# A change to a kernel

A Trainium2 kernel in Tile for eight cores. Each change is traced through the code before it is run; then its result is given, and at the end why.

## The inputs

From the reference program:

~~~python
kernel_name = 'mk_sandwich_d1_jaxref_r8_d74506'
~~~

The reference program's inputs, by name, type and shape, before any split over the cores:

~~~text
L0_attn_x: bfloat16 [16, 256, 128]
L0_attn_w_qkv: bfloat16 [384, 128]
L0_attn_b_qkv: bfloat16 [384]
L0_attn_w_o: bfloat16 [128, 128]
L0_attn_b_o: bfloat16 [128]
L0_ffn_Wqkv: bfloat16 [384, 128]
L0_ffn_bqkv: bfloat16 [384]
L0_ffn_Wo: bfloat16 [128, 128]
L0_ffn_bo: bfloat16 [128]
L0_ffn_g1: bfloat16 [128]
L0_ffn_be1: bfloat16 [128]
L0_ffn_g2: bfloat16 [128]
L0_ffn_be2: bfloat16 [128]
L0_ffn_Wg: bfloat16 [8, 128]
L0_ffn_W1: bfloat16 [8, 128, 512]
L0_ffn_b1: bfloat16 [8, 512]
L0_ffn_W2: bfloat16 [8, 512, 128]
L0_ffn_b2: bfloat16 [8, 128]
~~~

## The kernel

This version passes the check below.

~~~python
from contextlib import ExitStack
import ml_dtypes
import numpy as np
import concourse.bass as bass
import concourse.tile as tile
from concourse import mybir
from concourse.kernels.custom_comms.mesh import tile_mesh_allgather_device, tile_mesh_alltoall_device
F32 = mybir.dt.float32
BF16 = mybir.dt.bfloat16
F16 = mybir.dt.float16
ALU = mybir.AluOpType
AF = mybir.ActivationFunctionType
AX = mybir.AxisListType
EPS = 1e-5
GROUPS = [list(range(8))]
LN_EXP_SET = 6
CAP = 64
def input_shard_spec():
    return {"L0_attn_x": (("core_a", "core_b", "hbm"), None, None)}
def _consts():
    p = np.arange(128)
    eye = np.eye(128)
    pos = p % 8
    bf = np.zeros((128, 7, 128), np.float32)
    bf[:, 0] = eye
    bf[:, 1] = eye - 1.0 / 128
    bf[:, 2] = p[:, None] < p[None, :]
    bf[:, 3] = 1.0
    for r in range(8):
        bf[r, 4] = pos == r
        bf[r, 5] = -30000.0 * (pos != r)
    blk = np.zeros((128, 8, 64), np.float32)
    for r in range(8):
        blk[r, r] = 1.0
    for e in range(2):
        bf[e, 6, 64 * e : 64 * e + 64] = 1.0
    base = np.zeros((128, 2, 8), np.float32)
    base[0] = float(CAP) * np.arange(8)
    bf = np.concatenate([bf.reshape(128, -1), blk.reshape(128, -1), base.reshape(128, -1)], 1)
    f32 = np.zeros((128, 128 + 4 + 4 + 16 + 16), np.float32)
    f32[:, 0:128] = eye - 1.0 / 128
    for k in range(4):
        f32[:, 128 + k] = (p % 32) // 8 == k
        f32[:, 132 + k] = p + 128 * k
    f32[:, 136:152] = np.tile(float(CAP) * np.arange(8), 2)[None, :]
    f32[:, 152:168] = np.tile(8.0 - np.arange(8), 2)[None, :]
    h = np.zeros((128, 512 + 256), np.float16)
    h[:, :512] = np.arange(512)[None, :]
    h[:, 512:640] = eye
    h[:, 640:768] = 1.0
    return bf.astype(ml_dtypes.bfloat16), f32, h
def kernel(tc: tile.TileContext, ins: dict, outs: list) -> None:
    nc = tc.nc
    out = outs[0]
    x = ins["L0_attn_x"]
    cb_np, cf_np, ch_np = _consts()
    cb_d = nc.inline_tensor(cb_np, name="cb")
    cf_d = nc.inline_tensor(cf_np, name="cf")
    ch_d = nc.inline_tensor(ch_np, name="ch")
    V, A, G, T = nc.vector, nc.scalar, nc.gpsimd, nc.tensor
    with (
        tc.tile_pool(name="const", bufs=1) as cp,
        tc.tile_pool(name="work", bufs=1) as wk,
        tc.tile_pool(name="rot", bufs=3) as rot,
        tc.tile_pool(name="psa", bufs=2, space=bass.MemoryType.PSUM) as psa,
        tc.tile_pool(name="psp", bufs=1, space=bass.MemoryType.PSUM) as psp,
        ExitStack() as st1,
    ):
        A.add_instruction(
            mybir.InstLoadActFuncSet(
                name=nc.get_next_instruction_name(), engine=mybir.EngineType.Activation,
                act_func_set_id=LN_EXP_SET, ins=[], outs=[],
            )
        )
        psb = st1.enter_context(tc.tile_pool(name="psb", bufs=2, space=bass.MemoryType.PSUM))
        def acc(dt=F32, n=512):
            return psa.tile([128, n], dt, name="acc", tag="acc")
        def bank(which, dt=F32, n=512):
            return psp.tile([128, n], dt, name=which, tag=which)
        def wt(shape, dt, name):
            return wk.tile(shape, dt, name=name)
        x0 = wt([128, 4, 128], BF16, "x0")
        nc.sync.dma_start(out=x0[:].rearrange("p b d -> p (b d)"), in_=x[:, :, :].rearrange("s (n b) d -> (s n) (b d)", b=4))
        cb = cp.tile([128, cb_np.shape[1]], BF16, name="cb")
        nc.scalar.dma_start(out=cb[:, 0:256], in_=cb_d[:, 0:256])
        ident, cen, tri, ones_b, mskl, mskr = (cb[:, 128 * k : 128 * k + 128] for k in range(6))
        blk = cb[:, 896 : 896 + 512]
        base16 = cb[:, 1408:1424]
        blkT = cb[:, 768:896]
        wq1 = cp.tile([128, 3, 128], BF16, name="wq1")
        nc.scalar.dma_start(out=wq1[:], in_=ins["L0_attn_w_qkv"][:, :].rearrange("(t p) d -> p t d", p=128))
        brow = cp.tile([12, 128], BF16, name="brow")
        nc.sync.dma_start(out=brow[0:3, :], in_=ins["L0_attn_b_qkv"][:].rearrange("(t p) -> t p", p=128))
        cf = cp.tile([128, cf_np.shape[1]], F32, name="cf")
        G.dma_start(out=cf[:, 128:], in_=cf_d[:, 128:])
        wo1 = cp.tile([128, 128], BF16, name="wo1")
        nc.scalar.dma_start(out=wo1[:], in_=ins["L0_attn_w_o"][:, :])
        nc.sync.dma_start(out=brow[3:6, :], in_=ins["L0_ffn_bqkv"][:].rearrange("(t p) -> t p", p=128))
        wq2 = cp.tile([128, 3, 128], BF16, name="wq2")
        G.dma_start(out=wq2[:], in_=ins["L0_ffn_Wqkv"][:, :].rearrange("(t p) d -> p t d", p=128))
        wo2 = cp.tile([128, 128], BF16, name="wo2")
        G.dma_start(out=wo2[:], in_=ins["L0_ffn_Wo"][:, :])
        wg = cp.tile([8, 128], BF16, name="wg")
        G.dma_start(out=wg[:], in_=ins["L0_ffn_Wg"][:, :])
        G.dma_start(out=cf[:, 0:128], in_=cf_d[:, 0:128])
        for k, nm in enumerate(("L0_attn_b_o", "L0_ffn_bo", "L0_ffn_g1", "L0_ffn_be1")):
            nc.sync.dma_start(out=brow[6 + k : 7 + k, :], in_=ins[nm][:].unsqueeze(0))
        nc.sync.dma_start(out=cb[:, 256:], in_=cb_d[:, 256:])
        gb = cp.tile([128, 4, 128], BF16, name="gb")
        for k, nm in enumerate(("L0_ffn_g1", "L0_ffn_be1", "L0_ffn_g2", "L0_ffn_be2")):
            nc.sync.dma_start(out=gb[:, k, :], in_=ins[nm][:].partition_broadcast(128))
        ch = cp.tile([128, ch_np.shape[1]], F16, name="ch")
        nc.sync.dma_start(out=ch[:], in_=ch_d[:, :])
        iota, ident16, ones16 = ch[:, 0:512], ch[:, 512:640], ch[:, 640:768]
        b1p = cp.tile([128, 4, 128], BF16, name="b1p")
        G.memset(b1p[:], 0.0)
        nc.sync.dma_start(out=b1p[0:8, :, :], in_=ins["L0_ffn_b1"][:, :].rearrange("(k e) (c f) -> (e c) k f", e=2, c=4))
        b2p = cp.tile([128, 4, 128], BF16, name="b2p")
        G.memset(b2p[:], 0.0)
        nc.sync.dma_start(out=b2p[0:2, :, :], in_=ins["L0_ffn_b2"][:, :].rearrange("(k e) d -> e k d", e=2))
        w1 = cp.tile([128, 8, 512], BF16, name="w1")
        nc.sync.dma_start(out=w1[:], in_=ins["L0_ffn_W1"][:, :, :].rearrange("e d f -> d e f"))
        w2 = cp.tile([128, 32, 128], BF16, name="w2")
        nc.sync.dma_start(out=w2[:], in_=ins["L0_ffn_W2"][:, :, :].rearrange("e (c p) d -> p (e c) d", p=128))
        epsc = cp.tile([128, 1], F32, name="epsc")
        V.memset(epsc[:], EPS)
        def moments(src, n, name):
            st = wt([128, n, 6], F32, name + "_st")
            mv = wt([128, n, 2], F32, name + "_mv")
            for b in range(n):
                V.bn_stats(out=st[:, b, :], in_=src[:, b, :])
            for b in range(n):
                V.bn_aggr(out=mv[:, b, :], in_=st[:, b, :])
            return mv
        def rstd(mv, n, name):
            ln = wt([128, n], F32, name + "_ln")
            rs = wt([128, n], F32, name + "_rs")
            A.activation(out=ln[:], in_=mv[:, :, 1], func=AF.Ln, bias=epsc[:])
            A.activation(out=rs[:], in_=ln[:], func=AF.Exp, scale=-0.5)
            return rs
        def stats(src, n, name):
            mv = moments(src, n, name)
            return mv, rstd(mv, n, name)
        def norm(eng, dst, src, mv, rs, b):
            eng.tensor_scalar(
                out=dst, in0=src, scalar1=mv[:, b, 0:1], scalar2=rs[:, b : b + 1], op0=ALU.subtract, op1=ALU.mult
            )
        turn = iter(range(100))
        def crit(dt=F32, n=512):
            return bank("po%d" % (next(turn) % 2), dt, n)
        a32 = wt([128, 4, 128], F32, "a32")
        a16 = wt([128, 4, 128], BF16, "a16")
        alo = wt([128, 4, 128], BF16, "alo")
        def cpt(shape, dt, name):
            return cp.tile(shape, dt, name=name)
        bc, bcb = cpt([128, 12], F32, "bc"), cpt([128, 12], BF16, "bcb")
        wo1T, wq2T, wo2T = cpt([128, 128], BF16, "wo1T"), cpt([128, 3, 128], BF16, "wq2T"), cpt([128, 128], BF16, "wo2T")
        wgT, wgp, bo2c = cpt([128, 8], BF16, "wgT"), cpt([128, 8], F32, "wgp"), cpt([128, 1], F32, "bo2c")
        bo1p, bo2p = cpt([128, 128], BF16, "bo1p"), cpt([128, 128], BF16, "bo2p")
        gch, gcl, goh, gol = (cpt([128, 8], BF16, n) for n in ("gch", "gcl", "goh", "gol"))
        colb, lc = cpt([128, 2, 128], BF16, "colb"), cpt([128, 8], F32, "lc")
        G.memset(bo1p[:], 0.0)
        G.memset(bo2p[:], 0.0)
        def prep():
            pb = acc(BF16, 1024)
            T.transpose(pb[:, 0:12], brow[:], ident[0:12, 0:12])
            pw = acc()
            T.matmul(pw[:, 0:128], lhsT=wo1[:], rhs=cen, start=True, stop=True)
            A.copy(out=bc[:, 0:10], in_=pb[:, 0:10])
            A.copy(out=bcb[:, 0:10], in_=pb[:, 0:10])
            A.copy(out=wo1T[:], in_=pw[:, 0:128])
            yield
            pw = acc()
            T.matmul(pw[0:1, 0:128], lhsT=bcb[:, 2:3], rhs=wo1T[:], start=True, stop=False)
            T.matmul(pw[0:1, 0:128], lhsT=bcb[:, 6:7], rhs=cen, start=False, stop=True)
            A.copy(out=bo1p[0:1, :], in_=pw[0:1, 0:128])
            yield
            pt = acc(BF16, 1024)
            for t in range(3):
                T.transpose(pt[:, 128 * t : 128 * t + 128], wq2[:, t, :], ident)
            V.tensor_copy(out=wq2T[:].rearrange("p t e -> p (t e)"), in_=pt[:, 0:384])
            yield
            pb = acc(BF16, 1024)
            T.transpose(pb[:, 0:128], wo2[:], ident)
            T.transpose(pb[:, 128:136], wg[:], ident[0:8, 0:8])
            V.tensor_copy(out=wo2T[:], in_=pb[:, 0:128])
            V.tensor_copy(out=wgT[:], in_=pb[:, 128:136])
            V.tensor_scalar(out=wgp[:], in0=pb[:, 128:136], scalar1=bc[:, 8:9], scalar2=None, op0=ALU.mult)
            V.tensor_copy(out=colb[:, 1, :], in_=bc[:, 9:10].to_broadcast([128, 128]))
            yield
            pw = acc()
            T.matmul(pw[:, 0:8], lhsT=cf[:, 0:128], rhs=wgp[:], start=True, stop=True)
            V.tensor_copy(out=gch[:], in_=pw[:, 0:8])
            V.tensor_tensor(out=gcl[:], in0=pw[:, 0:8], in1=gch[:], op=ALU.subtract)
            yield
            pw = acc()
            T.matmul(pw[0:1, 0:128], lhsT=bcb[:, 5:6], rhs=wo2T[:], start=True, stop=False)
            T.matmul(pw[0:1, 0:128], lhsT=bcb[:, 7:8], rhs=ident, start=False, stop=True)
            V.tensor_copy(out=bo2p[0:1, :], in_=pw[0:1, 0:128])
            pw = acc()
            T.matmul(pw[:, 0:1], lhsT=wo2T[:], rhs=bcb[:, 5:6], start=True, stop=True)
            V.tensor_tensor(out=bo2c[:], in0=pw[:, 0:1], in1=bc[:, 7:8], op=ALU.add)
            V.tensor_copy(out=colb[:, 0, :], in_=bo2c[:].to_broadcast([128, 128]))
            yield
            pw = acc()
            T.matmul(pw[:, 0:8], lhsT=wo2[:], rhs=gch[:], start=True, stop=False)
            T.matmul(pw[:, 0:8], lhsT=wo2[:], rhs=gcl[:], start=False, stop=True)
            V.tensor_copy(out=goh[:], in_=pw[:, 0:8])
            V.tensor_tensor(out=gol[:], in0=pw[:, 0:8], in1=goh[:], op=ALU.subtract)
            pw = acc()
            T.matmul(pw[:, 0:8], lhsT=colb[:, 1, :], rhs=wgT[:], start=True, stop=True)
            V.tensor_copy(out=lc[:], in_=pw[:, 0:8])
            yield
        kT = wt([128, 512], BF16, "kT")
        qb = wt([128, 512], BF16, "qb")
        q4 = wt([128, 4, 512], BF16, "q4")
        vA = wt([128, 4, 16, 9], BF16, "vA")
        G.memset(vA[:, :, :, 8:9], 1.0)
        aT3 = wt([128, 2, 4, 64], BF16, "aT")
        aT = aT3[:].rearrange("p s b t -> p (s b t)")
        wq1T = cp.tile([128, 3, 128], BF16, name="wq1T")
        bc1 = cp.tile([128, 3], F32, name="bc1")
        pieces = prep()
        pqk = {}
        def masked_q(cs):
            for k in range(4):
                V.tensor_scalar(out=q4[:, k, cs], in0=qb[:, cs], scalar1=cf[:, 128 + k : 129 + k], scalar2=None, op0=ALU.mult)
        def qk(s, pq, pk):
            cs = slice(256 * s, 256 * s + 256)
            T.matmul(pq[:, 0:256], lhsT=wq1T[:, 0, :], rhs=aT[:, cs], start=True, stop=True)
            T.matmul(pk[:, 0:256], lhsT=wq1T[:, 1, :], rhs=aT[:, cs], start=True, stop=True)
            A.activation(out=kT[:, cs], in_=pk[:, 0:256], func=AF.Identity, bias=bc1[:, 1:2])
            V.tensor_scalar(out=qb[:, cs], in0=pq[:, 0:256], scalar1=bc1[:, 0:1], scalar2=None, op0=ALU.add)
        def values(s):
            pv = acc()
            for m in range(2):
                t = 2 * s + m
                T.matmul(pv[:, 128 * m : 128 * m + 128], lhsT=aT[:, 128 * t : 128 * t + 128], rhs=wq1T[:, 2, :], start=True, stop=True)
            V.tensor_copy(out=vA[:, 2 * s : 2 * s + 2, :, 0:8], in_=pv[:, 0:256].rearrange("p (t h c) -> p t h c", t=2, h=16))
        def setup():
            pt = crit(BF16, 1024)
            for t in range(3):
                T.transpose(pt[:, 128 * t : 128 * t + 128], wq1[:, t, :], ident)
            mv, rs = stats(x0, 4, "ln0")
            A.copy(out=wq1T[:].rearrange("p t e -> p (t e)"), in_=pt[:, 0:384])
            pb = acc(BF16, 1024)
            T.transpose(pb[:, 0:3], brow[0:3, :], ident[0:3, 0:3])
            A.copy(out=bc1[:], in_=pb[:, 0:3])
            for b in range(4):
                norm(V, a16[:, b, :], x0[:, b, :], mv, rs, b)
            pt = crit(BF16, 1024)
            for b in range(4):
                T.transpose(pt[:, 128 * b : 128 * b + 128], a16[:, b, :], ident)
            for s in range(2):
                (V.tensor_copy if s == 0 else A.copy)(
                    out=aT3[:, s], in_=pt[:, 0:512].rearrange("p (b s n) -> p s b n", b=4, s=2)[:, s],
                )
            next(pieces)
            big = [psb.tile([128, 1024], F32, name="pqk", tag="big") for _ in range(2)]
            qk(0, big[0], big[1])
            masked_q(slice(0, 128))
            qk(1, crit(), crit())
            values(0)
            scores(0)
            scores(1)
            next(pieces)
            masked_q(slice(256, 384))
            values(1)
            return mv, rs
        SC1 = float(1.0 / np.sqrt(np.float32(128)))
        SC2 = float(1.0 / np.sqrt(32.0))
        sct = {}
        steps = [(s, ip, m) for s in range(2) for ip in range(2) for m in range(2)]
        def scores(n):
            g, (s, ip, m) = n // 8, steps[n % 8]
            sc = sct[n] = psb.tile([128, 1024], F32, name="sc", tag="big")
            for i2 in range(2):
                i = 2 * ip + i2
                T.matmul(
                    sc[:, 512 * i2 : 512 * i2 + 512].rearrange("p (j l) -> p j l", j=4),
                    lhsT=kT[32 * i : 32 * i + 32, 256 * s + 128 * m : 256 * s + 128 * m + 128],
                    rhs=q4[32 * i : 32 * i + 32, :, 256 * s + 128 * g : 256 * s + 128 * g + 128],
                    start=True, stop=True, tile_position=(32 * i, 0),
                )
        hTs, pos = {}, {}
        def heads(g, s):
            po = pos.pop((g, s))
            pov = po[:, 0:144].rearrange("p (h c) -> p h c", h=16)
            rc = wt([128, 16], F32, "rc%d%d" % (g, s))
            V.reciprocal(out=rc[:], in_=pov[:, :, 8])
            hd = wt([128, 16, 8], BF16, "hd%d%d" % (g, s))
            V.tensor_tensor(out=hd[:], in0=pov[:, :, 0:8], in1=rc[:].unsqueeze(2).to_broadcast([128, 16, 8]), op=ALU.mult)
            return hd
        def turn_heads(g, s, hd):
            pt = acc(BF16, 1024)
            T.transpose(pt[:, 0:128], hd[:].rearrange("p h c -> p (h c)"), ident)
            V.tensor_copy(
                out=hTs[g][:].rearrange("p (b s n) -> p s b n", b=2, s=2)[:, s],
                in_=pt[:, 0:128].rearrange("p (b n) -> p b n", b=2),
            )
        def step(n, mid=None):
            g, (s, ip, m) = n // 8, steps[n % 8]
            if n % 8 == 0:
                hTs[g] = wt([128, 256], BF16, "hT%d" % g)
            if (ip, m) == (0, 0):
                pos[g, s] = bank("po%d" % s)
            e = rot.tile([128, 8, 128], BF16, name="ex", tag="ex")
            A.activation(out=e[:].rearrange("p j l -> p (j l)"), in_=sct.pop(n)[:], func=AF.Exp, scale=SC1)
            if n + 2 < 16:
                scores(n + 2)
            if mid:
                mid()
            pov = pos[g, s][:, 0:144].rearrange("p (h c) -> p h c", h=16)
            for ij in range(8):
                h = 8 * ip + ij
                T.matmul(
                    pov[:, h, :], lhsT=e[:, ij, :], rhs=vA[:, 2 * s + m, h, :],
                    start=(ip == 0 and m == 0 and ij == 0), stop=(m == 1), skip_group_check=True,
                )
        prs, x1ss, lns = {}, {}, {}
        def residual(g, part):
            if part == 0:
                prs[g] = acc() if g == 0 else bank("po0")
            kw = dict(start=part == 0, stop=False, skip_group_check=True)
            prv = prs[g][:, 0:256].rearrange("p (b d) -> p b d", b=2)
            bs = slice(2 * g, 2 * g + 2)
            if part == 0:
                T.matmul(prv, lhsT=ident, rhs=a16[:, bs, :], **kw)
            elif part == 1:
                T.matmul(prv, lhsT=ident, rhs=alo[:, bs, :], **kw)
            else:
                T.matmul(prv, lhsT=ones_b, rhs=bo1p[:].unsqueeze(1).to_broadcast([128, 2, 128]), **kw)
        def project(g):
            prv = prs[g][:, 0:256].rearrange("p (b d) -> p b d", b=2)
            for b in range(2):
                T.matmul(
                    prv[:, b, :], lhsT=hTs[g][:, 128 * b : 128 * b + 128], rhs=wo1T[:], start=False, stop=True, skip_group_check=True
                )
            lns[g] = moments(prv, 2, "ln1%d" % g)
        def finish1(g):
            prv = prs[g][:, 0:256].rearrange("p (b d) -> p b d", b=2)
            rs = rstd(lns[g], 2, "ln1%d" % g)
            x1s = x1ss[g] = wt([128, 2, 128], F32, "x1s%d" % g)
            for b in range(2):
                V.scalar_tensor_tensor(
                    out=x1s[:, b, :], in0=prv[:, b, :], scalar=rs[:, b : b + 1], in1=x0[:, 2 * g + b, :], op0=ALU.mult, op1=ALU.add
                )
        def exchange(g, x1s):
            x1 = wt([128, 2, 128], F32, "x1%d" % g)
            tile_mesh_alltoall_device(
                tc, x1[:].rearrange("p b d -> p (b d)"), x1s[:].rearrange("p b d -> p (b d)"),
                pattern="R (s a S) f -> S (R s a) f", sizes={"S": 8, "R": 8, "s": 2, "a": 8}, replica_groups=GROUPS,
            )
            return x1
        g1b, be1b, g2b, be2b = (gb[:, k, :] for k in range(4))
        q2s, v2s = [], []
        for g in range(2):
            q2 = wt([128, 4, 256], BF16, "q2%d" % g)
            G.memset(q2[:], 0.0)
            v2 = wt([128, 2, 4, 33], BF16, "v2%d" % g)
            G.memset(v2[:, :, :, 32:33], 1.0)
            q2s.append(q2)
            v2s.append(v2)
        x1 = [None, None]
        ET = mybir.EngineType
        with tc.manual_schedule(engines={ET.PE, ET.Activation, ET.DVE}):
            mv, rs = setup()
            for b in range(4):
                norm(G, a32[:, b, :], x0[:, b, :], mv, rs, b)
                G.tensor_tensor(out=alo[:, b, :], in0=a32[:, b, :], in1=a16[:, b, :], op=ALU.subtract)
            hd = {}
            mids = {
                4: lambda: turn_heads(0, 0, hd[0]),
                8: lambda: turn_heads(0, 1, hd[1]),
                9: lambda: project(0),
                12: lambda: turn_heads(1, 0, hd[2]),
            }
            for n in range(16):
                step(n, mids.get(n))
                if n % 4 == 3:
                    hd[n // 4] = heads(n // 8, n // 4 % 2)
                if n < 2:
                    masked_q(slice(256 * n + 128, 256 * n + 256))
                if n < 5:
                    next(pieces, None)
                if n in (5, 6, 7):
                    residual(0, n - 5)
                elif n == 11:
                    finish1(0)
                    x1[0] = exchange(0, x1ss[0])
                elif n in (13, 14, 15):
                    residual(1, n - 13)
            turn_heads(1, 1, hd[3])
            project(1)
            finish1(1)
            x1[1] = exchange(1, x1ss[1])
        st1.close()
        psc = st1.enter_context(tc.tile_pool(name="psc", bufs=4, space=bass.MemoryType.PSUM))
        def layer2(g, x1):
            N = lambda nm: "%s%d" % (nm, g)
            def bk(tag, dt=F32, n=512):
                if g == 1:
                    return psc.tile([128, n], dt, name="cc", tag="cc")
                return acc(dt, n) if tag == "acc" else bank(tag, dt, n)
            ev = V.tensor_copy if g == 0 else A.copy
            mv, rs = stats(x1, 2, N("ln2"))
            c16 = wt([128, 2, 128], BF16, N("c16"))
            c32 = wt([128, 2, 128], F32, N("c32"))
            clo = wt([128, 2, 128], BF16, N("clo"))
            for b in range(2):
                norm(V, c16[:, b, :], x1[:, b, :], mv, rs, b)
            for b in range(2):
                norm(G, c32[:, b, :], x1[:, b, :], mv, rs, b)
                G.tensor_tensor(out=clo[:, b, :], in0=c32[:, b, :], in1=c16[:, b, :], op=ALU.subtract)
            pt = bk("acc", BF16, 1024)
            for b in range(2):
                T.transpose(pt[:, 128 * b : 128 * b + 128], c16[:, b, :], ident)
            cT = wt([128, 256], BF16, N("cT"))
            ev(out=cT[:], in_=pt[:, 0:256])
            pq = bk("acc")
            T.matmul(pq[:, 0:256], lhsT=wq2T[:, 0, :], rhs=cT[:], start=True, stop=True)
            pk = bk("acc")
            T.matmul(pk[:, 0:256], lhsT=wq2T[:, 1, :], rhs=cT[:], start=True, stop=True)
            q2, v2 = q2s[g], v2s[g]
            k2 = wt([128, 256], BF16, N("k2"))
            if g == 1:
                A.activation(out=k2[:], in_=pk[:, 0:256], func=AF.Identity, bias=bc[:, 4:5])
            else:
                V.tensor_scalar(out=k2[:], in0=pk[:, 0:256], scalar1=bc[:, 4:5], scalar2=None, op0=ALU.add)
            for h in range(4):
                ps = slice(32 * h, 32 * h + 32)
                if h == 3:
                    A.activation(out=q2[ps, h, :], in_=pq[ps, 0:256], func=AF.Identity, bias=bc[ps, 3:4])
                else:
                    V.tensor_scalar(out=q2[ps, h, :], in0=pq[ps, 0:256], scalar1=bc[ps, 3:4], scalar2=None, op0=ALU.add)
            pv = bk("acc")
            for b in range(2):
                T.matmul(pv[:, 128 * b : 128 * b + 128], lhsT=cT[:, 128 * b : 128 * b + 128], rhs=wq2T[:, 2, :], start=True, stop=True)
            ev(out=v2[:, :, :, 0:32], in_=pv[:, 0:256].rearrange("p (t h c) -> p t h c", t=2, h=4))
            po = bk("po1")
            pov = po[:, 0:264].rearrange("p (b h c) -> p b h c", b=2, h=4)
            h2 = wt([128, 2, 128], BF16, N("h2"))
            scs = []
            for b in range(2):
                sc = bk("acc")
                scs.append(sc)
                scv = sc[:].rearrange("p (h q) -> p h q", h=4)
                T.matmul(scv, lhsT=mskl, rhs=mskr.unsqueeze(1).to_broadcast([128, 4, 128]), start=True, stop=False)
                T.matmul(scv, lhsT=k2[:, 128 * b : 128 * b + 128], rhs=q2[:, :, 128 * b : 128 * b + 128], start=False, stop=True)
            for b in range(2):
                e = rot.tile([128, 4, 128], BF16, name="e2", tag="e2")
                A.activation(out=e[:].rearrange("p h q -> p (h q)"), in_=scs[b][:], func=AF.Exp, scale=SC2)
                for h in range(4):
                    T.matmul(
                        pov[:, b, h, :], lhsT=e[:, h, :], rhs=v2[:, b, h, :],
                        start=(b == 0 and h == 0), stop=True, skip_group_check=True,
                    )
            rc = wt([128, 2, 4], F32, N("rc2"))
            V.reciprocal(out=rc[:], in_=pov[:, :, :, 32])
            V.tensor_tensor(
                out=h2[:].rearrange("p b (h c) -> p b h c", h=4), in0=pov[:, :, :, 0:32],
                in1=rc[:].unsqueeze(3).to_broadcast([128, 2, 4, 32]), op=ALU.mult,
            )
            pt = bk("acc", BF16, 1024)
            for b in range(2):
                T.transpose(pt[:, 128 * b : 128 * b + 128], clo[:, b, :], ident)
            cTl = wt([128, 256], BF16, N("cTl"))
            ev(out=cTl[:], in_=pt[:, 0:256])
            pr = bk("po0")
            prv = pr[:, 0:256].rearrange("p (b d) -> p b d", b=2)
            for b in range(2):
                T.matmul(prv[:, b, :], lhsT=ident, rhs=c16[:, b, :], start=(b == 0), stop=False, skip_group_check=True)
                T.matmul(prv[:, b, :], lhsT=ident, rhs=clo[:, b, :], start=False, stop=False, skip_group_check=True)
                T.matmul(prv[:, b, :], lhsT=ones_b, rhs=bo2p[:], start=False, stop=False, skip_group_check=True)
            h2T = wt([128, 2, 128], BF16, N("h2T"))
            pt = bk("acc", BF16, 1024)
            for b in range(2):
                T.transpose(pt[:, 128 * b : 128 * b + 128], h2[:, b, :], ident)
            ev(out=h2T[:].rearrange("p b d -> p (b d)"), in_=pt[:, 0:256])
            for b in range(2):
                T.matmul(prv[:, b, :], lhsT=h2T[:, b, :], rhs=wo2T[:], start=False, stop=True, skip_group_check=True)
            pg = bk("po1")
            pgv = pg[:, 0:16].rearrange("p (b e) -> p b e", b=2)
            for b in range(2):
                bs = slice(128 * b, 128 * b + 128)
                kw = dict(skip_group_check=True)
                T.matmul(pgv[:, b, :], lhsT=cT[:, bs], rhs=gch[:], start=(b == 0), stop=False, **kw)
                T.matmul(pgv[:, b, :], lhsT=cT[:, bs], rhs=gcl[:], start=False, stop=False, **kw)
                T.matmul(pgv[:, b, :], lhsT=cTl[:, bs], rhs=gch[:], start=False, stop=False, **kw)
                T.matmul(pgv[:, b, :], lhsT=colb[:, 0, :], rhs=gch[:], start=False, stop=False, **kw)
                T.matmul(pgv[:, b, :], lhsT=h2T[:, b, :], rhs=goh[:], start=False, stop=False, **kw)
                T.matmul(pgv[:, b, :], lhsT=h2T[:, b, :], rhs=gol[:], start=False, stop=True, **kw)
            mv, rs = stats(prv, 2, N("ln3"))
            u = wt([128, 2, 128], F32, N("u"))
            y16 = wt([128, 2, 128], BF16, N("y16"))
            for b in range(2):
                V.scalar_tensor_tensor(out=u[:, b, :], in0=prv[:, b, :], scalar=mv[:, b, 0:1], in1=g1b, op0=ALU.subtract, op1=ALU.mult)
            lg = wt([128, 2, 8], F32, N("lg"))
            mx = wt([128, 2], F32, N("mx"))
            mi = wt([128, 2], F32, N("mi"))
            oh = wt([128, 2, 8], BF16, N("oh"))
            sl = wt([128, 2, 8], F32, N("sl"))
            slot = wt([128, 2], F32, N("slot"))
            rank8 = cf[:, 152:168].rearrange("p (b e) -> p b e", b=2)
            bc8 = lambda t: t[:].unsqueeze(2).to_broadcast([128, 2, 8])
            for b in range(2):
                V.scalar_tensor_tensor(out=lg[:, b, :], in0=pgv[:, b, :], scalar=rs[:, b : b + 1], in1=lc[:], op0=ALU.mult, op1=ALU.add)
            V.tensor_reduce(out=mx[:], in_=lg[:], axis=AX.X, op=ALU.max)
            for b in range(2):
                V.scalar_tensor_tensor(out=lg[:, b, :], in0=lg[:, b, :], scalar=mx[:, b : b + 1], in1=rank8[:, b, :], op0=ALU.is_ge, op1=ALU.mult)
            V.tensor_reduce(out=mi[:], in_=lg[:], axis=AX.X, op=ALU.max)
            V.tensor_tensor(out=oh[:], in0=rank8, in1=bc8(mi), op=ALU.is_equal)
            for b in range(2):
                V.scalar_tensor_tensor(out=y16[:, b, :], in0=u[:, b, :], scalar=rs[:, b : b + 1], in1=be1b, op0=ALU.mult, op1=ALU.add)
            pp = bk("po1")
            ppv = pp[:, 0:16].rearrange("p (b e) -> p b e", b=2)
            T.matmul(pp[:, 0:16], lhsT=ones_b, rhs=base16, start=True, stop=False, skip_group_check=True)
            T.matmul(pp[:, 0:16], lhsT=tri, rhs=oh[:].rearrange("p b e -> p (b e)"), start=False, stop=False, skip_group_check=True)
            T.matmul(ppv[:, 1, :], lhsT=ones_b, rhs=oh[:, 0, :], start=False, stop=True, skip_group_check=True)
            V.tensor_tensor(out=sl[:], in0=ppv, in1=oh[:], op=ALU.mult)
            V.tensor_reduce(out=slot[:], in_=sl[:], axis=AX.X, op=ALU.add)
            D = wt([128, 2, 512], BF16, N("D"))
            dg = wt([128, 2, 128], F16, N("dg"))
            for b in range(2):
                V.tensor_scalar(out=D[:, b, :], in0=iota, scalar1=slot[:, b : b + 1], scalar2=None, op0=ALU.is_equal)
            for b in range(2):
                G.tensor_scalar(out=dg[:, b, :], in0=ident16, scalar1=slot[:, b : b + 1], scalar2=None, op0=ALU.mult)
            pd = bk("acc")
            for b in range(2):
                T.matmul(pd[:], lhsT=y16[:, b, :], rhs=D[:, b, :], start=(b == 0), stop=(b == 1))
            xd = wt([128, 512], BF16, N("xd"))
            A.copy(out=xd[:, 0:256], in_=pd[:, 0:256])
            V.tensor_copy(out=xd[:, 256:512], in_=pd[:, 256:512])
            ps = bk("po1")
            T.matmul(ps[:, 0:256], lhsT=ones16, rhs=dg[:].rearrange("p b t -> p (b t)"), start=True, stop=True)
            slb = wt([128, 256], F16, N("slb"))
            A.copy(out=slb[:], in_=ps[:, 0:256])
            DT = wt([128, 4, 256], BF16, N("DT"))
            for k in range(4):
                V.tensor_scalar(out=DT[:, k, :], in0=slb[:], scalar1=cf[:, 132 + k : 133 + k], scalar2=None, op0=ALU.is_equal)
            osb = wt([128, 4, 128], BF16, N("osb"))
            pm = bk("po0")
            pmv = pm[:, 0:256].rearrange("p (b d) -> p b d", b=2)
            for b in range(2):
                T.matmul(pmv[:, b, :], lhsT=ident, rhs=y16[:, b, :], start=(b == 0), stop=False, skip_group_check=True)
            hes = {}
            def up(k):
                ph = bk("acc")
                T.matmul(ph[:], lhsT=b1p[:, k, :], rhs=blk, start=True, stop=False, skip_group_check=True)
                for e2 in range(2):
                    e = 2 * k + e2
                    for c in range(4):
                        o = 256 * e2 + 64 * c
                        T.matmul(
                            ph[:, o : o + 64], lhsT=w1[:, e, 128 * c : 128 * c + 128], rhs=xd[:, 64 * e : 64 * e + 64],
                            start=False, stop=(e2 == 1 and c == 3), skip_group_check=True,
                        )
                he = hes[k] = rot.tile([128, 2, 4, 64], BF16, name="he", tag="he")
                hev = he[:].rearrange("p e c t -> p (e c t)")
                A.activation(out=hev, in_=ph[:], func=AF.Relu)
            def down(k):
                po = bk("po1")
                T.matmul(po[:, 0:128], lhsT=blkT, rhs=b2p[:, k, :], start=True, stop=False, skip_group_check=True)
                for c in range(4):
                    for e2 in range(2):
                        T.matmul(
                            po[64 * e2 : 64 * e2 + 64, 0:128], lhsT=hes[k][:, e2, c, :], rhs=w2[:, 4 * (2 * k + e2) + c, :],
                            start=False, stop=(c == 3), tile_position=(0, 64 * e2), skip_group_check=True,
                        )
                (V.tensor_copy if k % 2 else A.copy)(out=osb[:, k, :], in_=po[:, 0:128])
            def combine(k):
                for b in range(2):
                    T.matmul(
                        pmv[:, b, :], lhsT=DT[:, k, 128 * b : 128 * b + 128], rhs=osb[:, k, :],
                        start=False, stop=(k == 3), skip_group_check=True,
                    )
            up(0)
            up(1)
            for k in range(4):
                down(k)
                if k + 2 < 4:
                    up(k + 2)
                if k:
                    combine(k - 1)
            combine(3)
            z = wt([128, 2, 128], F32, N("z"))
            mv, rs = stats(pmv, 2, N("ln4"))
            z4 = wt([128, 2, 128], F32, N("z4"))
            for b in range(2):
                V.scalar_tensor_tensor(out=z[:, b, :], in0=pmv[:, b, :], scalar=mv[:, b, 0:1], in1=g2b, op0=ALU.subtract, op1=ALU.mult)
            for b in range(2):
                V.scalar_tensor_tensor(out=z4[:, b, :], in0=z[:, b, :], scalar=rs[:, b : b + 1], in1=be2b, op0=ALU.mult, op1=ALU.add)
            mv, rs = stats(z4, 2, N("ln5"))
            for b in range(2):
                V.tensor_scalar(out=z4[:, b, :], in0=z4[:, b, :], scalar1=mv[:, b, 0:1], scalar2=None, op0=ALU.subtract)
            fin = wt([128, 2, 128], BF16, N("fin"))
            for b in range(2):
                V.scalar_tensor_tensor(out=fin[:, b, :], in0=z4[:, b, :], scalar=rs[:, b : b + 1], in1=x1[:, b, :], op0=ALU.mult, op1=ALU.add)
            return fin
        def gather(g, fin):
            al = wt([128, 8, 256], BF16, "al%d" % g)
            tile_mesh_allgather_device(tc, al[:], fin[:].rearrange("p b d -> p (b d)"), "R p f -> S p R f", replica_groups=GROUPS)
            ov = out[:, :, :].rearrange("s (a R g b) d -> g (s a) R (b d)", R=8, a=8, g=2)[g]
            for k in range(2):
                (nc.sync, nc.gpsimd if g == 0 else nc.scalar)[k].dma_start(out=ov[:, 4 * k : 4 * k + 4], in_=al[:, 4 * k : 4 * k + 4, :])
        for g in range(2):
            gather(g, layer2(g, x1[g]))
~~~

## The check

Each version is built for the chip and then run in the instruction-level simulator with its race detector on. The run must end, and the outputs must be finite and agree with the reference within bounds. A version can fail by a data race, a semaphore race, a deadlock, NaN or inf, wrong values, a read of memory that it has not written, or a refusal by the build. The simulator fills memory that was never written with NaN and refuses most reads of bytes that still belong to an earlier tile. Tile gives a tile its slot at its first write; tiles of one tag take their slots in the order in which the code first writes them, while other ready work may be reordered; a deadlock over slots is found when the kernel is built.

## Change 1, to the kernel above

~~~diff
--- before.py
+++ after.py
@@ -150,12 +150,13 @@
             return bank("po%d" % (next(turn) % 2), dt, n)
         a32 = wt([128, 4, 128], F32, "a32")
         a16 = wt([128, 4, 128], BF16, "a16")
-        alo = wt([128, 4, 128], BF16, "alo")
+        alo = wt([128, 2, 128], BF16, "alo")
         def cpt(shape, dt, name):
             return cp.tile(shape, dt, name=name)
         bc, bcb = cpt([128, 12], F32, "bc"), cpt([128, 12], BF16, "bcb")
         wo1T, wq2T, wo2T = cpt([128, 128], BF16, "wo1T"), cpt([128, 3, 128], BF16, "wq2T"), cpt([128, 128], BF16, "wo2T")
         wgT, wgp, bo2c = cpt([128, 8], BF16, "wgT"), cpt([128, 8], F32, "wgp"), cpt([128, 1], F32, "bo2c")
+        bo1b = cpt([128, 128], F32, "bo1b")
         bo1p, bo2p = cpt([128, 128], BF16, "bo1p"), cpt([128, 128], BF16, "bo2p")
         gch, gcl, goh, gol = (cpt([128, 8], BF16, n) for n in ("gch", "gcl", "goh", "gol"))
         colb, lc = cpt([128, 2, 128], BF16, "colb"), cpt([128, 8], F32, "lc")
@@ -173,7 +174,11 @@
             pw = acc()
             T.matmul(pw[0:1, 0:128], lhsT=bcb[:, 2:3], rhs=wo1T[:], start=True, stop=False)
             T.matmul(pw[0:1, 0:128], lhsT=bcb[:, 6:7], rhs=cen, start=False, stop=True)
-            A.copy(out=bo1p[0:1, :], in_=pw[0:1, 0:128])
+            V.tensor_copy(out=bo1p[0:1, :], in_=pw[0:1, 0:128])
+            yield
+            pw = acc()
+            T.matmul(pw[:, 0:128], lhsT=ones_b, rhs=bo1p[:], start=True, stop=True)
+            V.tensor_copy(out=bo1b[:], in_=pw[:, 0:128])
             yield
             pt = acc(BF16, 1024)
             for t in range(3):
@@ -298,7 +303,7 @@
                 out=hTs[g][:].rearrange("p (b s n) -> p s b n", b=2, s=2)[:, s],
                 in_=pt[:, 0:128].rearrange("p (b n) -> p b n", b=2),
             )
-        def step(n, mid=None):
+        def step(n):
             g, (s, ip, m) = n // 8, steps[n % 8]
             if n % 8 == 0:
                 hTs[g] = wt([128, 256], BF16, "hT%d" % g)
@@ -308,8 +313,6 @@
             A.activation(out=e[:].rearrange("p j l -> p (j l)"), in_=sct.pop(n)[:], func=AF.Exp, scale=SC1)
             if n + 2 < 16:
                 scores(n + 2)
-            if mid:
-                mid()
             pov = pos[g, s][:, 0:144].rearrange("p (h c) -> p h c", h=16)
             for ij in range(8):
                 h = 8 * ip + ij
@@ -318,32 +321,38 @@
                     start=(ip == 0 and m == 0 and ij == 0), stop=(m == 1), skip_group_check=True,
                 )
         prs, x1ss, lns = {}, {}, {}
-        def residual(g, part):
+        def residual(part):
             if part == 0:
-                prs[g] = acc() if g == 0 else bank("po0")
+                prs[1] = bank("po0")
             kw = dict(start=part == 0, stop=False, skip_group_check=True)
-            prv = prs[g][:, 0:256].rearrange("p (b d) -> p b d", b=2)
-            bs = slice(2 * g, 2 * g + 2)
+            prv = prs[1][:, 0:256].rearrange("p (b d) -> p b d", b=2)
             if part == 0:
-                T.matmul(prv, lhsT=ident, rhs=a16[:, bs, :], **kw)
+                T.matmul(prv, lhsT=ident, rhs=a16[:, 2:4, :], **kw)
             elif part == 1:
-                T.matmul(prv, lhsT=ident, rhs=alo[:, bs, :], **kw)
+                T.matmul(prv, lhsT=ident, rhs=alo[:], **kw)
             else:
                 T.matmul(prv, lhsT=ones_b, rhs=bo1p[:].unsqueeze(1).to_broadcast([128, 2, 128]), **kw)
         def project(g):
+            if g == 0:
+                prs[0] = acc()
             prv = prs[g][:, 0:256].rearrange("p (b d) -> p b d", b=2)
             for b in range(2):
                 T.matmul(
-                    prv[:, b, :], lhsT=hTs[g][:, 128 * b : 128 * b + 128], rhs=wo1T[:], start=False, stop=True, skip_group_check=True
+                    prv[:, b, :], lhsT=hTs[g][:, 128 * b : 128 * b + 128], rhs=wo1T[:],
+                    start=(g == 0), stop=True, skip_group_check=True,
                 )
+            if g == 0:
+                r1 = wt([128, 2, 128], F32, "r1")
+                V.tensor_tensor(out=r1[:], in0=prv, in1=a32[:, 0:2, :], op=ALU.add)
+                prv = r1
+            prs[g] = prv
             lns[g] = moments(prv, 2, "ln1%d" % g)
         def finish1(g):
-            prv = prs[g][:, 0:256].rearrange("p (b d) -> p b d", b=2)
             rs = rstd(lns[g], 2, "ln1%d" % g)
             x1s = x1ss[g] = wt([128, 2, 128], F32, "x1s%d" % g)
             for b in range(2):
                 V.scalar_tensor_tensor(
-                    out=x1s[:, b, :], in0=prv[:, b, :], scalar=rs[:, b : b + 1], in1=x0[:, 2 * g + b, :], op0=ALU.mult, op1=ALU.add
+                    out=x1s[:, b, :], in0=prs[g][:, b, :], scalar=rs[:, b : b + 1], in1=x0[:, 2 * g + b, :], op0=ALU.mult, op1=ALU.add
                 )
         def exchange(g, x1s):
             x1 = wt([128, 2, 128], F32, "x1%d" % g)
@@ -365,31 +374,35 @@
         ET = mybir.EngineType
         with tc.manual_schedule(engines={ET.PE, ET.Activation, ET.DVE}):
             mv, rs = setup()
-            for b in range(4):
-                norm(G, a32[:, b, :], x0[:, b, :], mv, rs, b)
-                G.tensor_tensor(out=alo[:, b, :], in0=a32[:, b, :], in1=a16[:, b, :], op=ALU.subtract)
             hd = {}
-            mids = {
+            posts = {
                 4: lambda: turn_heads(0, 0, hd[0]),
                 8: lambda: turn_heads(0, 1, hd[1]),
                 9: lambda: project(0),
                 12: lambda: turn_heads(1, 0, hd[2]),
             }
             for n in range(16):
-                step(n, mids.get(n))
+                step(n)
+                if n in posts:
+                    posts[n]()
                 if n % 4 == 3:
                     hd[n // 4] = heads(n // 8, n // 4 % 2)
                 if n < 2:
                     masked_q(slice(256 * n + 128, 256 * n + 256))
-                if n < 5:
+                if n < 6:
                     next(pieces, None)
-                if n in (5, 6, 7):
-                    residual(0, n - 5)
-                elif n == 11:
+                if n == 0:
+                    for b in range(4):
+                        norm(G, a32[:, b, :], x0[:, b, :], mv, rs, b)
+                        if b < 2:
+                            G.tensor_tensor(out=a32[:, b, :], in0=a32[:, b, :], in1=bo1b[:], op=ALU.add)
+                        else:
+                            G.tensor_tensor(out=alo[:, b - 2, :], in0=a32[:, b, :], in1=a16[:, b, :], op=ALU.subtract)
+                if n == 11:
                     finish1(0)
                     x1[0] = exchange(0, x1ss[0])
                 elif n in (13, 14, 15):
-                    residual(1, n - 13)
+                    residual(n - 13)
             turn_heads(1, 1, hd[3])
             project(1)
             finish1(1)
~~~

### Trace

1. The diff, hunk by hunk.
 - `alo` shrinks from `[128, 4, 128]` to `[128, 2, 128]` BF16, and a new const tile `bo1b` `[128,128]` F32 appears.
 - In `prep()` the copy into `bo1p[0:1, :]` moves from ACT to DVE. A new piece does one matmul of `ones_b` with `bo1p` into an `acc` tile and copies it to `bo1b`.
 - `step` loses `mid`, whose work now runs after `step(n)` from `posts`.
 - `residual` serves only g=1, on bank `po0`. `project(0)` takes a fresh `acc` tile, uses `start=True`, adds `a32` into a new tile `r1`, and stores `r1` in `prs[0]`.
 - `finish1` reads `prs[g][:, b, :]` directly.
 - In the main loop, the GpSimd norms move from before the loop to n=0, `a32[:, 0:2]` gains `bo1b`, `alo` is built for b=2,3 only, and the `next(pieces, None)` bound goes from 5 to 6.

2. Count of the pieces. Does every part of `prep()` still run? The yields now are: bc, bo1p, bo1b, wq2T, wo2T/wgT, gch, bo2p/bo2c, goh/lc, which makes eight. `setup()` calls `next(pieces)` twice and `if n < 6:` adds six, so all eight run. The last, which writes `goh`, `gol` and `lc` for `layer2`, runs at n=5.

3. `bo1b` before its first read. At n=0 the order in the code is `step(0)`, `masked_q`, `next(pieces, None)` (third piece: writes `bo1b`), then the `if n == 0:` block whose GpSimd add reads `bo1b[:]`. The write is traced first, so the read depends on it. Had the block stayed before the loop, the add would have preceded the write; it does not.

4. Contents of `bo1b`. The matmul contracts over 128 partitions of `bo1p`. Row 0 is the bias; are rows 1 to 127 defined? `G.memset(bo1p[:], 0.0)` stands before `prep` is first advanced, and the DVE copy overwrites row 0 only. `ones_b` is `cb[:, 384:512]`, loaded by the `cb[:, 256:]` DMA and filled by `bf[:, 3] = 1.0`. Every partition of the result therefore holds the bias row. Both operands are BF16 in SBUF, the output is F32 in one bank, and the DVE copy out of PSUM is allowed.

5. The values for g=0. Before, the bank held a16 + alo + bias + attention projection. Now `r1` = projection + (`a32` + bias). `a32` is the F32 norm that a16 + alo approximated, so the sum is the same up to a smaller rounding. The columns agree: `a32[:, 0:2, :]` are b=0,1, which is what `bs = slice(0, 2)` selected for g=0. The mean is still not subtracted in `finish1`; the projection weight and bias are centred by `cen` and the norm has zero mean, as before.

6. Flags in `project(0)`. Two matmuls with `start=True` share a bank, at columns 0:128 and 128:256. Does the second spoil the first? The Trainium skill's PSUM page says the first-matmul flag clears written bits over the bank and leaves the data. Each b is a single matmul with nothing accumulated afterwards, so b=0's values stay and DVE reads both.

7. Flags in `project(1)`. `start=(g == 0)` is False. `residual(0)` at n=13 starts with `start=True` over all 256 columns, parts 1 and 2 add at n=14 and 15, and `project(1)` follows the loop. The bits are set on all columns, so it accumulates. `rhs=alo[:]` is `[128,2,128]`, filled from `alo[:, b - 2, :]` for b=2,3, indices 0 and 1. No other line uses `alo`.

8. Types through `prs`. After `project(0)`, `prs[0]` is the tile `r1`; `moments` and `finish1` index it as `[:, b, :]`, legal just as for `x0`. For g=1 `prs[1]` becomes the rearranged view, indexed the same way. `project(0)` runs at n=9 and `finish1(0)` at n=11, so the view is never taken twice.

9. The moved `mid` work. n=4: `hd[0]` was made at n=3. n=8: `hd[1]` from n=7. n=9: `project(0)` needs both halves of `hTs[0]`, turned at 4 and 8. n=12: `hd[2]` from n=11. Since `turn_heads(0, 1, ...)` names g=0, the creation of `hTs[1]` in `step(8)` does not disturb it. All readers still follow their writers.

10. PSUM slots. Can `acc` with two slots block PE in its fixed order? At n=4 the sequence is turn_heads' tile, then two tiles of piece seven; n=5 has two more; n=8 one; n=9 `prs[0]`; n=12 and the end one each. Each is drained by DVE instructions traced directly after its matmuls, before the next tile's readers. `prs[0]` is last read by the add into `r1`, so its slot is free well before n=12; the old version held it from n=5 through `finish1`. `po0` passes from `pos[1, 0]` (read by `heads` at n=11) to `prs[1]` at n=13, unchanged. No ring of slots forms.

11. Cross-engine waits. DVE's add at n=9 waits for GpSimd's `a32`; GpSimd waits for `bo1b` from DVE at n=0, and `mv`, `rs`, `a16` from setup. These edges all point backward in the trace. Could GpSimd be stuck ahead of the memsets that DVE needs? The memsets of `bo1p`, `vA` and `b1p` depend on nothing from this block, and GpSimd is outside the manual set, so ready work goes first.

12. Operand rules. GpSimd touches `a32`, `x0`, `a16`, `bo1b`, `alo`, all SBUF, never PSUM. DVE's add has one PSUM input and one SBUF input, within the limit. The in-place add writes each partition that the same core reads, and Tile orders it after the norm. Space changes by +512 (`bo1b`), +1024 (`r1`), −512 (`alo`) bytes per partition, with pools far from full.

13. Weighing. The riskiest new access is GpSimd's read of `bo1b`, a value produced inside a generator; it closes because `next(pieces, None)` stands before `if n == 0:` and is the third advance. The next is the doubled `start=True` in one bank, closed by single-shot groups. No open fault remains, so the forecast is that the version passes.

Verdict before the run: it passes the check (chance of passing: 93 in 100).

### Result

The version passed the check.

## Why change 1 passed

A near version read memory that it had not written, or went out of bounds:

~~~text
concourse.bass_interp.WorkerFailure: Worker process crashed during simulation: 1 (exit code 1), 2 (exit code 1), 3 (exit code 1), 4 (exit code 1), 5 (exit code 1), 6 (exit code 1), 7 (exit code 1), 8 (exit code 1)
Worker 1 raised RuntimeError: Attempt to read data for sbuf tensor bo1b_168 (id: 33) accessed memory that's uninitialized
(The other workers' errors are in this exception's `raised`, and on stderr.)
~~~

From that version to this one:

~~~diff
--- before.py
+++ after.py
@@ -375,10 +375,4 @@
         with tc.manual_schedule(engines={ET.PE, ET.Activation, ET.DVE}):
             mv, rs = setup()
-            for b in range(4):
-                norm(G, a32[:, b, :], x0[:, b, :], mv, rs, b)
-                if b < 2:
-                    G.tensor_tensor(out=a32[:, b, :], in0=a32[:, b, :], in1=bo1b[:], op=ALU.add)
-                else:
-                    G.tensor_tensor(out=alo[:, b - 2, :], in0=a32[:, b, :], in1=a16[:, b, :], op=ALU.subtract)
             hd = {}
             posts = {
@@ -398,4 +392,11 @@
                 if n < 6:
                     next(pieces, None)
+                if n == 0:
+                    for b in range(4):
+                        norm(G, a32[:, b, :], x0[:, b, :], mv, rs, b)
+                        if b < 2:
+                            G.tensor_tensor(out=a32[:, b, :], in0=a32[:, b, :], in1=bo1b[:], op=ALU.add)
+                        else:
+                            G.tensor_tensor(out=alo[:, b - 2, :], in0=a32[:, b, :], in1=a16[:, b, :], op=ALU.subtract)
                 if n == 11:
                     finish1(0)
~~~

The place most easily broken is GpSimd's read of `bo1b` in `G.tensor_tensor(out=a32[:, b, :], in0=a32[:, b, :], in1=bo1b[:], op=ALU.add)`. The tile is filled inside the generator by `V.tensor_copy(out=bo1b[:], in_=pw[:, 0:128])`, in the third piece of `prep()`. `setup()` advances `pieces` twice, so the third advance is `next(pieces, None)` in the loop at n=0. In this version the block under `if n == 0:` stands after that call, so the copy is traced first. Tile tracks dependencies by the accesses traced so far, so the add waits for the copy.

The near version has the same block directly after `mv, rs = setup()`, with only two pieces done: `bo1p` was written, `bo1b` was not. The add had no earlier writer to wait for, and the message names it: "sbuf tensor bo1b_168 ... accessed memory that's uninitialized". Moving the block is the whole difference between the two versions.

The rule, from the code and the message: a read is ordered only after writes that the Python code has already issued, and a generator issues its writes when it is advanced.

The rest of the change also holds: `alo` has two blocks and indices 0 and 1, and `prs[0]` becomes `r1` before `finish1(0)`.

On a chip. No chip run of this version is shown, and a pass in the simulator leaves that open.

The trace in hindsight. The forecast was right. Step 3 decided it: it counted the third advance of `pieces` at n=0 before the GpSimd add, and named the earlier placement as the one that would put the add before the write, which is what the near version's message shows.

Step 10's tile counts are right: the third piece runs at n=0, so the seventh, `bo2p`/`bo2c`, runs at n=4 and the eighth, `goh`/`lc`, at n=5, and each takes two `acc()` tiles. 

Step 11 rested on a guess about GpSimd's ready order; the pass settles that doubt, and the slot doubt of step 10.

To carry over. When a read is added of a tile that a generator piece writes, count the `next()` calls made before the read in code order and confirm that the writing piece is among them.
